# Weight-slot pairing of expert tiles, output-add semaphores split by tile parity, and the table columns that drive both

A Trainium2 kernel in raw Bass, reviewed for correctness before it was run.

## The reference

~~~python
import numpy as np
import jax
import jax.numpy as jnp
def _softmax(x, axis=-1):
    return jax.nn.softmax(x, axis=axis)
def _gelu(x):
    return jax.nn.gelu(x, approximate=True)
def _silu(x):
    return jax.nn.silu(x)
def _sigmoid(x):
    return jax.nn.sigmoid(x)
def _layernorm(x, axis=-1, eps=1e-05):
    m = jnp.mean(x, axis=axis, keepdims=True)
    v = jnp.var(x, axis=axis, keepdims=True)
    return (x - m) / jnp.sqrt(v + eps)
def _scatter_add(tgt, idx, src, axis=0):
    return tgt.at[idx].add(src)
def _segment_sum(src, seg, n):
    return jax.ops.segment_sum(src, seg, n)
kernel_name = 'mk_adaln_ffn_d1_seqx_r8_98e348'
def setup_inputs(seed: int=0):
    np.random.seed(seed)
    _w = jnp.asarray
    def _rec_inputs():
        import jax
        import jax.numpy as jnp
        _rk = jax.random.key(seed)
        x = -7.109e-05 + 0.9999 * jax.random.normal(jax.random.fold_in(_rk, 1), (128, 32, 256), jnp.float32)
        _lenS = 32 - jax.random.randint(jax.random.fold_in(_rk, 7), (128,), 0, max(1, 32 // 4) + 1, jnp.int32)
        _lenS2 = 32 - jax.random.randint(jax.random.fold_in(_rk, 8), (128,), 0, max(1, 32 // 4) + 1, jnp.int32)
        itok_B_1_198 = jax.random.randint(jax.random.fold_in(_rk, 11), (128,), 1, 199, jnp.int32)
        return (x, itok_B_1_198)
    x, itok_B_1_198 = _rec_inputs()
    def _L0_cond_setup():
        import jax, jax.numpy as jnp
        import numpy as np
        B, C, T = (128, 32, 256)
        S, D = (200, 32)
        key = jax.random.key(seed)
        k1, k2, k3 = jax.random.split(key, 3)
        x = jax.random.normal(k1, (B, C, T), dtype=jnp.float32)
        conditions = jax.random.randint(k2, (B,), 0, S, dtype=jnp.int64)
        weights = jax.random.normal(k3, (S, C, D), dtype=jnp.float32) / jnp.sqrt(jnp.float32(C))
        return {'x': x, 'conditions': conditions, 'weights': weights}
    _L0_cond_all = _L0_cond_setup()
    _L0_cond_in = {k: v for k, v in _L0_cond_all.items() if k in ('weights',)}
    del _L0_cond_all
    def _L0_ffn_setup():
        import jax, jax.numpy as jnp
        import numpy as np
        H, LAT, INTER, E, G, TOPK_G, TOP_K = (256, 128, 128, 32, 4, 2, 8)
        SHARED_INTER = 512
        ROUTED_SCALE = 2.5
        B, S = (2, 128)
        def relu2(x):
            return jnp.square(jax.nn.relu(x))
        key = jax.random.key(seed)
        ks = jax.random.split(key, 9)
        w = 0.02
        return {'hidden_states': jax.random.normal(ks[0], (B, S, H), jnp.float32), 'gate_w': jax.random.normal(ks[1], (E, H), jnp.float32) * w, 'gate_bias': jax.random.normal(ks[2], (E,), jnp.float32) * w, 'fc1_w': jax.random.normal(ks[3], (LAT, H), jnp.float32) * w, 'fc2_w': jax.random.normal(ks[4], (H, LAT), jnp.float32) * w, 'w1': jax.random.normal(ks[5], (E, INTER, LAT), jnp.float32) * w, 'w2': jax.random.normal(ks[6], (E, LAT, INTER), jnp.float32) * w, 'shared_up_w': jax.random.normal(ks[7], (SHARED_INTER, H), jnp.float32) * w, 'shared_down_w': jax.random.normal(ks[8], (H, SHARED_INTER), jnp.float32) * w}
    _L0_ffn_all = _L0_ffn_setup()
    _L0_ffn_in = {k: v for k, v in _L0_ffn_all.items() if k in ('gate_w', 'gate_bias', 'fc1_w', 'fc2_w', 'w1', 'w2', 'shared_up_w', 'shared_down_w')}
    del _L0_ffn_all
    return {'x': x, 'itok_B_1_198': itok_B_1_198, 'L0_cond_weights': _L0_cond_in['weights'], 'L0_ffn_gate_w': _L0_ffn_in['gate_w'], 'L0_ffn_gate_bias': _L0_ffn_in['gate_bias'], 'L0_ffn_fc1_w': _L0_ffn_in['fc1_w'], 'L0_ffn_fc2_w': _L0_ffn_in['fc2_w'], 'L0_ffn_w1': _L0_ffn_in['w1'], 'L0_ffn_w2': _L0_ffn_in['w2'], 'L0_ffn_shared_up_w': _L0_ffn_in['shared_up_w'], 'L0_ffn_shared_down_w': _L0_ffn_in['shared_down_w']}
def reference(x, itok_B_1_198, L0_cond_weights, L0_ffn_gate_w, L0_ffn_gate_bias, L0_ffn_fc1_w, L0_ffn_fc2_w, L0_ffn_w1, L0_ffn_w2, L0_ffn_shared_up_w, L0_ffn_shared_down_w):
    import jax
    import jax.numpy as jnp
    def _L0_cond_ref(x, conditions, weights):
        import jax, jax.numpy as jnp
        import numpy as np
        B, C, T = (128, 32, 256)
        S, D = (200, 32)
        w = weights[conditions]
        return jnp.einsum('bct,bcd->bdt', x, w)
    def _L0_ffn_ref(hidden_states, gate_w, gate_bias, fc1_w, fc2_w, w1, w2, shared_up_w, shared_down_w):
        import jax, jax.numpy as jnp
        import numpy as np
        H, LAT, INTER, E, G, TOPK_G, TOP_K = (256, 128, 128, 32, 4, 2, 8)
        SHARED_INTER = 512
        ROUTED_SCALE = 2.5
        B, S = (2, 128)
        def relu2(x):
            return jnp.square(jax.nn.relu(x))
        orig_shape = hidden_states.shape
        x = hidden_states.reshape(-1, H)
        T = x.shape[0]
        logits = jnp.einsum('th,eh->te', x.astype(jnp.float32), gate_w)
        scores = jax.nn.sigmoid(logits)
        sb = scores + gate_bias
        grp = sb.reshape(T, G, E // G)
        group_scores = jax.lax.top_k(grp, 2)[0].sum(-1)
        _, gidx = jax.lax.top_k(group_scores, TOPK_G)
        gmask = jax.nn.one_hot(gidx, G, dtype=sb.dtype).sum(1)
        masked = jnp.where(gmask[:, :, None] > 0, grp, -jnp.inf).reshape(T, E)
        _, topi = jax.lax.top_k(masked, TOP_K)
        wsel = jnp.take_along_axis(scores, topi, axis=1)
        wsel = wsel / wsel.sum(-1, keepdims=True) * ROUTED_SCALE
        cw = jnp.zeros((T, E), jnp.float32).at[jnp.arange(T)[:, None], topi].add(wsel)
        x_lat = x @ fc1_w.T
        h = relu2(jnp.einsum('tl,eil->eti', x_lat, w1))
        h = h * cw.T[:, :, None]
        y_lat = jnp.einsum('eti,eli->tl', h, w2)
        routed = y_lat @ fc2_w.T
        shared = relu2(x @ shared_up_w.T) @ shared_down_w.T
        return (shared + routed).reshape(orig_shape)
    x = x + _L0_ffn_ref(_L0_cond_ref(x, itok_B_1_198, L0_cond_weights), L0_ffn_gate_w, L0_ffn_gate_bias, L0_ffn_fc1_w, L0_ffn_fc2_w, L0_ffn_w1, L0_ffn_w2, L0_ffn_shared_up_w, L0_ffn_shared_down_w)
    return x
_drawn_inputs = setup_inputs
def setup_inputs(seed=0):
    import zlib
    import numpy as np
    out = dict(_drawn_inputs(seed))
    spreads = {}
    factors = {'L0_ffn_gate_w': 8.0,
     'L0_ffn_gate_bias': 8.0,
     'L0_ffn_fc1_w': 8.0,
     'L0_ffn_fc2_w': 8.0,
     'L0_ffn_w1': 8.0,
     'L0_ffn_w2': 8.0,
     'L0_ffn_shared_up_w': 8.0,
     'L0_ffn_shared_down_w': 8.0}
    for name, (base, spread) in spreads.items():
        noise = np.random.default_rng([zlib.crc32(name.encode()), seed]).standard_normal(out[name].shape)
        drawn = base * np.exp(spread * noise) if base else spread * noise
        out[name] = jnp.asarray(drawn.astype(out[name].dtype))
    for name, factor in factors.items():
        out[name] = (out[name] * factor).astype(out[name].dtype)
    return out
~~~

## The kernel before

This version passed the check below.

Parts that the change does not touch are left out, as marked.

~~~python
from contextlib import ExitStack
import concourse.bass as bass
from concourse import mybir
B, C, H = 128, 32, 256
EXPERTS, LAT, INTER = 32, 128, 128
GROUPS, TOP_GROUPS, TOP_K = 4, 2, 8
GROUP_SIZE = EXPERTS // GROUPS
SHARED = 512
ROUTED_SCALE = 2.5
P = 128
TOKENS = B * C
BANK = 512
BT = BANK // P
BLOCKS = TOKENS // BANK
TILES = TOKENS // P
BATCH_TILE = P // C
HALVES = H // P
UNIT = 2 * BANK
SHARED_CHUNKS = SHARED // P
SHARED_UNITS = BLOCKS * 2
X_RING = 7
XC_RING = 4
SPLIT_ORDER = [1, 2, 0, 3]
ROWS_RING = 8
S_RING = 4
BATCH_BLOCKS = [2, 2, 2, 1, 1]
BATCHES = len(BATCH_BLOCKS)
FIRST_BLOCK = [sum(BATCH_BLOCKS[:n]) for n in range(BATCHES + 1)]
BATCH_OF = [k for k, n in enumerate(BATCH_BLOCKS) for _ in range(n)]
FIRST_TILE = [BT * n for n in FIRST_BLOCK]
NT = [BT * n for n in BATCH_BLOCKS]
NB = max(NT)
SCORES_RING = 4
SLOTS = TOKENS * TOP_GROUPS
BIG_TILES = SLOTS // BANK
SMALL_TILES = GROUPS - 1
X_TILES = BIG_TILES + SMALL_TILES
ROWS_OF = [BT] * BIG_TILES + [BT * (GROUPS - 1 - n) // GROUPS for n in range(SMALL_TILES)]
SIZE = [P * n for n in ROWS_OF]
PARTS = [-(-n // 2) for n in ROWS_OF]
PARTS_TO = [sum(PARTS[:n]) for n in range(X_TILES + 1)]
ADDS_TO = [sum(ROWS_OF[:n]) for n in range(X_TILES + 1)]
REGION = TOKENS + BANK
DUMMY = GROUPS * REGION
ROWS = DUMMY + BANK
ID = LAT + EXPERTS
ROW = ID + 1
PAIRS = GROUP_SIZE // 2
SHIFT = float(1 << 20)
BIG = 1e38
TAKEN = -3e38
TINY = 1e-30
INVERSE_ROOT = float(0x5f1ffff9)
STEP_LESS, STEP_ALL = 0.703952009, 1.68191391
WARM_UP = 80
DMA = 16
UP0 = 0
DOWN0 = UP0 + HALVES * SHARED
GF = LAT + EXPERTS
GF0 = DOWN0 + SHARED_CHUNKS * H
FC2_0 = GF0 + HALVES * GF
SMALL = FC2_0 + H
REST = SMALL - GF0
K0 = 0
TRI0 = K0 + GROUPS * BLOCKS
TILE0 = TRI0 + GROUPS * GROUPS
FIRST0 = TILE0 + BIG_TILES * GROUPS
REGION0 = FIRST0 + BIG_TILES
SMALL0 = REGION0 + GROUPS
INDEX0 = SMALL0 + SMALL_TILES
TABLE_CONSTS = INDEX0 + GROUPS
T_ROW, T_GROUP, T_NEED = (n * X_TILES for n in range(3))
T_PAD = 3 * X_TILES
TABLE = T_PAD + GROUPS
def adaln_ffn(nc, x, cond, cond_w, gate_b, ids, pad_rows, region, table_consts, up_w, down_w, rest_w, experts_raw, out):
    f32, f32r, i32 = mybir.dt.float32, mybir.dt.float32r, mybir.dt.int32
    ALU, ACT, AX = mybir.AluOpType, mybir.ActivationFunctionType, mybir.AxisListType
    x_rows = x.rearrange("b c h -> (b c) h").rearrange("(n p) h -> p n h", p=P)
    out_rows = out[0:TOKENS, :].rearrange("(n p) h -> p n h", p=P)
    cond_dram = nc.dram_tensor("cond_dram", (B, C, C), f32).ap()
    rows_dram = nc.dram_tensor("rows_dram", (ROWS, ROW), f32).ap()
    w_dram = nc.dram_tensor("w_dram", (GROUPS, P, PAIRS, 2, 2, 2 * P), f32).ap()
    s_dram = nc.dram_tensor("s_dram", (S_RING, EXPERTS * BANK), f32).ap()
    with ExitStack() as ctx:
        def sb(name, shape, dt=f32):
            return ctx.enter_context(nc.sbuf_tensor(name, shape, dt))
        def sem(name):
            return ctx.enter_context(nc.semaphore(name))
        def sems(name, n):
            return [sem(f"{name}{i}") for i in range(n)]
        x_in = sb("x_in", [P, X_RING, BT, H])
        cond_bd = sb("cond_bd", [P, TILES, P])
        scale_ring = cond_bd[:, :, :].rearrange("q n d -> q (n d)").rearrange("q (u t) -> q u t", u=PAIRS)
        cond_sb = sb("cond_sb", [P, 1], i32)
        xc_hi = sb("xc_hi", [P, XC_RING, HALVES, BANK], f32r)
        xc_lo = sb("xc_lo", [P, XC_RING, HALVES, BANK], f32r)
        small_hi = sb("small_hi", [P, SMALL], f32r)
        small_lo = sb("small_lo", [P, SMALL], f32r)
        w_ring = sb("w_ring", [P, 2, PAIRS, 2, 2, 2 * P], f32r)
        scaled = sb("scaled", [P, 2, UNIT])
        act_full = sb("act_full", [P, 2, UNIT])
# ... lines 102 to 127 left out
        first, count, second, group_score, rank_at, low, high = (
            sb(n, [P, NB, GROUPS])
            for n in ("first", "count", "second", "group_score", "rank_at", "low", "high"))
        group_gt, group_eq = (sb(n, [P, NB, GROUPS, GROUPS]) for n in ("group_gt", "group_eq"))
        total = sb("total", [P, NB])
# ... lines 133 to 142 left out
        t_skip = sb("t_skip", [1, GROUPS])
        t_past = sb("t_past", [1, BIG_TILES, GROUPS])
        t_jump = sb("t_jump", [1, BIG_TILES, GROUPS])
        t_rest, t_rank = (sb(n, [1, GROUPS]) for n in ("t_rest", "t_rank"))
        t_over, t_same = (sb(n, [1, GROUPS, GROUPS]) for n in ("t_over", "t_same"))
        t_spare = sb("t_spare", [1, 1])
        t_place = sb("t_place", [1, SMALL_TILES])
        t_is, t_part = (sb(n, [1, SMALL_TILES, GROUPS]) for n in ("t_is", "t_part"))
        t_group = sb("t_group", [1, X_TILES])
        t_row = sb("t_row", [1, X_TILES])
        table = sb("table", [1, TABLE], i32)
        raw_up = scaled[:, 0, :]
        raw_down = scaled[:, 1, :]
        raw_rest = act_full[:, 0, 0:REST]
        raw_experts = res[:, :, :]
        cond_rows = routing[:, :, :].rearrange("q a c -> q (a c)")
        h_banks = ctx.enter_context(nc.psum_tensor("h_banks", [P, 2, UNIT], f32))
        y_banks = ctx.enter_context(nc.psum_tensor("y_banks", [P, UNIT], f32))
        t_banks = ctx.enter_context(nc.psum_tensor("t_banks", [P, 2, BANK], f32))
        rank_ps = t_banks[:, 0, 2 * GF:2 * GF + NB * GROUPS].rearrange("q (n g) -> q n g", g=GROUPS)
        count_ps = t_banks[:, 1, 2 * GF:2 * GF + GROUPS]
        gf_tiles = t_banks[:, :, 0:2 * GF].rearrange("q a (m c) -> q a m c", c=GF)
        x_loaded = sems("x_loaded", X_RING)
        cond_idx_loaded = sem("cond_idx_loaded")
        bias_loaded = sem("bias_loaded")
# ... lines 168 to 172 left out
        cond_gathered = sem("cond_gathered")
        cond_stored = sems("cond_stored", 2)
        cond_loaded = sems("cond_loaded", 2)
        shared_stored = sems("shared_stored", X_RING)
        w_stored = [sems(f"w_stored{slot}_", 2) for slot in range(2)]
        dummy_stored = sem("dummy_stored")
        out_zeroed = sem("out_zeroed")
        pads_stored = sem("pads_stored")
        rows_scattered = sem("rows_scattered")
        rows_loaded = sems("rows_loaded", ROWS_RING)
        w_loaded = [sems(f"w_loaded{slot}_", PAIRS) for slot in range(2)]
        s_stored = sems("s_stored", S_RING)
        scale_loaded = sems("scale_loaded", PAIRS)
        out_added = sem("out_added")
        const_step = sem("const_step")
        consts_ready = sem("consts_ready")
        cond_zeroed = sem("cond_zeroed")
        ids_ready = sem("ids_ready")
        xc_ready = sem("xc_ready")
        lat_ready = sem("lat_ready")
        up_ready = sem("up_ready")
        down_done = sem("down_done")
        rank_ready = sem("rank_ready")
        x_transposed = sem("x_transposed")
        s_transposed = sem("s_transposed")
        h_ready = sem("h_ready")
        experts_done = sem("experts_done")
        fc2_done = sem("fc2_done")
        table_loaded = sem("table_loaded")
        wt_hi = sem("wt_hi")
        w_hi = sem("w_hi")
        xc_hi_ready = sem("xc_hi_ready")
        lat_copied = sem("lat_copied")
# ... lines 206 to 235 left out
        def pair(t, i, u):
            return t[:, u % 2, :].rearrange("q (m t) -> q m t", m=2)[:, :, 0:SIZE[i]]
        def three(w_hi, w_lo, v_hi, v_lo):
            return ((w_hi, v_hi), (w_lo, v_hi), (w_hi, v_lo))
        def tiles_of(k):
# ... lines 241 to 244 left out
        def _(sp):
            sp.dma_start(cond_sb[:, :], cond.rearrange("(b a) -> b a", a=1)).then_inc(cond_idx_loaded, DMA)
            def load_x(b):
                sp.dma_start(x_in[:, b % X_RING, :, :], x_rows[:, BT * b:BT * (b + 1), :])\
                    .then_inc(x_loaded[b % X_RING], DMA)
            def load_raw(g):
                if g > 0:
                    sp.wait_ge(w_hi, 2 * g)
                    sp.wait_ge(w_lo, 2 * g)
                sp.dma_start(raw_experts, experts_raw[g]).then_inc(raw_loaded, DMA)
            sp.dma_start(raw_rest, rest_w).then_inc(rest_loaded, DMA)
# ... lines 256 to 291 left out
            def store_split(g):
                for w in range(2):
                    sp.wait_ge(w_hi, 2 * g + w + 1)
                    sp.wait_ge(w_lo, 2 * g + w + 1)
                    sp.dma_start(w_dram[SPLIT_ORDER[g], :, :, w], w_ring[:, g % 2, :, w].bitcast(f32)).then_inc(w_stored[g % 2][w], DMA)
            def next_x(b):
                sp.wait_ge(shared_stored[b % X_RING], DMA)
# ... lines 299 to 306 left out
            store_shared(2)
            store_split(2)
            load_raw(3)
            store_shared(3)
            store_shared(4)
            row_of, group_of, need_of = [], [], []
            def load_rows(i):
                row_of.append(sp.value_load(table[0:1, T_ROW + i:T_ROW + i + 1], min_val=0, max_val=DUMMY))
                if i >= ROWS_RING:
                    sp.wait_ge(out_added, ADDS_TO[i - ROWS_RING + 1] * DMA)
                src = rows_dram[bass.ds(row_of[i], SIZE[i]), :].rearrange("(p j) c -> p j c", j=ROWS_OF[i])
                sp.dma_start(tile_rows[:, i % ROWS_RING, 0:ROWS_OF[i], :], src)\
                    .then_inc(rows_loaded[i % ROWS_RING], DMA)
            def read_group(i):
                group_of.append(sp.value_load(table[0:1, T_GROUP + i:T_GROUP + i + 1], min_val=0, max_val=GROUPS - 1))
                need_of.append(sp.value_load(table[0:1, T_NEED + i:T_NEED + i + 1], min_val=0, max_val=1))
            def load_weights(i, u):
                if i >= 2:
                    sp.wait_ge(experts_done, PAIRS * (i - 2) + u + 1)
                src = w_dram[bass.ds(group_of[i], 1), :, u].rearrange("a p w h c -> (a p) w h c")
                sp.dma_start(w_ring[:, i % 2, u].bitcast(f32), src, cond=need_of[i]).then_inc(w_loaded[i % 2][u], DMA)
            def load_scale(i, u):
                if i > 0:
                    sp.wait_ge(scaled_ready, PAIRS * (i - 1) + u + 1)
                if u == 0:
                    sp.wait_ge(s_stored[i % S_RING], (i // S_RING + 1) * DMA)
                of_group = s_dram[i % S_RING, 0:EXPERTS * SIZE[i]].rearrange("(g n) -> g n", g=GROUPS)
                src = of_group[bass.ds(group_of[i], 1), 2 * u * SIZE[i]:(2 * u + 2) * SIZE[i]]
                sp.dma_start(scale_ring[:, u, 0:2 * SIZE[i]], src.to_broadcast([P, 2 * SIZE[i]]))\
                    .then_inc(scale_loaded[u], DMA)
            sp.wait_ge(ends_ready, 1)
            for g in range(GROUPS):
                pad = sp.value_load(table[0:1, T_PAD + g:T_PAD + g + 1], min_val=g * REGION,
                                    max_val=g * REGION + TOKENS)
                sp.dma_start(rows_dram[bass.ds(pad, BANK), :], pad_rows).then_inc(pads_stored, DMA)
            def splits_stored(slot):
                for w in range(2):
                    sp.wait_ge(w_stored[slot][w], GROUPS // 2 * DMA)
            store_shared(5)
            sp.wait_ge(table_ready, 1)
            read_group(0)
            splits_stored(0)
            for u in range(PAIRS):
                load_weights(0, u)
            store_split(3)
            sp.wait_ge(pads_stored, GROUPS * DMA)
            sp.wait_ge(dummy_stored, DMA)
            sp.wait_ge(rows_scattered, scatters(BATCHES - 1))
            load_rows(0)
            load_rows(1)
            store_shared(6)
            for u in range(PAIRS):
                load_scale(0, u)
            read_group(1)
            splits_stored(1)
            for u in range(PAIRS):
                load_weights(1, u)
            for i in range(2, 4):
                load_rows(i)
            store_shared(7)
            for i in range(X_TILES):
                for u in range(PAIRS):
                    if u == 3 and i + 4 < X_TILES:
                        load_rows(i + 4)
                    if i + 1 < X_TILES:
                        if u == 0 and i > 0:
                            read_group(i + 1)
                        load_scale(i + 1, u)
                        if i > 0:
                            load_weights(i + 1, u)
            sp.wait_ge(out_added, ADDS_TO[X_TILES] * DMA)
        @block.gpsimd
        def _(pool):
            pool.memset(zero[:, :], 0.0).then_inc(const_step, 1)
            pool.memset(ident[:, :], 0.0).then_inc(const_step, 1)
            pool.memset(before[:, :, :], 0.0).then_inc(const_step, 1)
            pool.memset(tri[:, :], 0.0).then_inc(const_step, 1)
            pool.wait_ge(const_step, 4)
            pool.affine_select(out=ident[:, :], in_=ident[:, :], compare_op=ALU.not_equal, fill=1.0, base=0,
                               pattern=[[-1, P]], channel_multiplier=1).then_inc(consts_ready, 1)
            pool.wait_ge(cond_idx_loaded, DMA)
            pool.indirect_dma_start(
                cond_rows, None, cond_w.rearrange("s c d -> s (c d)"),
                bass.IndirectOffsetOnAxis(ap=cond_sb[:, 0:1], axis=0)).then_inc(cond_gathered, DMA)
            pool.memset(cond_bd[:, :, :], 0.0).then_inc(cond_zeroed, 1)
            pool.affine_select(out=before[:, :, :], in_=before[:, :, :], compare_op=ALU.is_ge, fill=1.0, base=0,
                               pattern=[[-1, GROUPS], [1, GROUPS]], channel_multiplier=0).then_inc(consts_ready, 1)
            pool.affine_select(out=tri[:, :], in_=tri[:, :], compare_op=ALU.is_ge, fill=1.0, base=0,
                               pattern=[[-1, P]], channel_multiplier=1).then_inc(consts_ready, 1)
            pool.memset(ones[:, :], 1.0).then_inc(consts_ready, 1)
            def set_ids(k):
                if k == 0:
                    pool.wait_ge(consts_loaded, 3 * DMA)
                pool.tensor_copy(payload[:, tiles_of(k), ID:ROW].bitcast(i32), ids_sb[:, tiles_of(k)].unsqueeze(2))\
                    .then_inc(ids_ready, 1)
            def scatter(k):
                pool.wait_ge(ids_ready, k + 1)
                pool.wait_ge(lat_copied, FIRST_BLOCK[k + 1])
                pool.wait_ge(s_ready, k + 1)
                pool.wait_ge(idx_ready, k + 1)
                for n in range(FIRST_TILE[k], FIRST_TILE[k + 1]):
                    if n == FIRST_TILE[k] + BT and k < 2:
                        pool.wait_ge(rows_scattered, TOP_GROUPS * n * DMA)
                    for which in range(TOP_GROUPS):
                        pool.indirect_dma_start(
                            rows_dram, bass.IndirectOffsetOnAxis(ap=slot_idx[:, which, n:n + 1], axis=0),
                            payload[:, n, :], None).then_inc(rows_scattered, DMA)
            for k in range(BATCHES):
                set_ids(k)
            for k in range(BATCHES):
                scatter(k)
            for b in range(BLOCKS):
                if b >= BLOCKS - X_RING:
                    pool.wait_ge(shared_stored[b % X_RING], (b // X_RING + 1) * DMA)
            pool.wait_ge(out_zeroed, 2 * DMA)
            for i in range(X_TILES):
                pool.wait_ge(rows_loaded[i % ROWS_RING], (i // ROWS_RING + 1) * DMA)
                if i > 0:
                    pool.wait_ge(out_added, ADDS_TO[i] * DMA)
                for j in range(ROWS_OF[i]):
                    if j % 2 == 0:
                        pool.wait_ge(res_ready, PARTS_TO[i] + j // 2 + 1)
                    pool.indirect_dma_start(
                        out, bass.IndirectOffsetOnAxis(ap=tile_rows[:, i % ROWS_RING, j, ID:ROW].bitcast(i32), axis=0),
                        res[:, i % 2, j * H:(j + 1) * H], None, compute_op=ALU.add).then_inc(out_added, DMA)
        @block.tensor
        def _(pe):
            pe.wait_ge(consts_ready, 1)
            for _ in range(WARM_UP):
                pe.transpose(y_banks[:, 0:P], ident[:, :], ident[:, :])
            turn = [0]
            slot_user = {}
            gates, ranks = [0], [0]
            def take_slot(kind, n):
# ... lines 441 to 446 left out
                slot_of[kind, n] = s
                return s
            def project(b):
                pe.wait_ge(x_loaded[b % X_RING], (b // X_RING + 1) * DMA)
# ... lines 451 to 536 left out
            def transpose_x(i):
                pe.wait_ge(rows_loaded[i % ROWS_RING], (i // ROWS_RING + 1) * DMA)
                pe.wait_ge(s_t_copied, min(i + 2, X_TILES) if i > 0 else 1)
                for j in range(ROWS_OF[i]):
                    last = pe.transpose(t_banks[:, 0, j * P:(j + 1) * P], tile_rows[:, i % ROWS_RING, j, 0:LAT], ident[:, :])
                last.then_inc(x_transposed, 1)
            def transpose_s(i):
                pe.wait_ge(s_rows_ready, i + 1)
                if i == 0:
                    pe.wait_ge(lat_copied, BLOCKS)
                    pe.wait_ge(scores_ready, BLOCKS)
                    pe.wait_ge(rank_read, BATCHES)
                else:
                    pe.wait_ge(x_hi_ready, max(1, i - 1))
                    pe.wait_ge(x_lo_ready, max(1, i - 1))
                if i == 2:
                    pe.wait_ge(s_t_copied, 2)
                pe.transpose(t_banks[0:ROWS_OF[i] * EXPERTS, 0, 0:P],
                             s_rows[:, i % 2, 0:ROWS_OF[i], :].rearrange("q j e -> q (j e)"),
                             ident[:, :])\
                    .then_inc(s_transposed, 1)
            def experts_up(i, u):
                if u == 0:
                    pe.wait_ge(x_hi_ready, i + 1)
                    pe.wait_ge(x_lo_ready, i + 1)
                if i < 2:
                    pe.wait_ge(w_hi, 2 * (GROUPS - 1 + i))
                    pe.wait_ge(w_lo, 2 * (GROUPS - 1 + i))
                pe.wait_ge(w_loaded[i % 2][u], (i // 2 + 1) * DMA)
                s = take_slot("e", PAIRS * i + u)
                for m in range(2):
                    e = slice(m * P, (m + 1) * P)
                    terms = three(w_ring[:, i % 2, u, 0, 0, e], w_ring[:, i % 2, u, 0, 1, e],
                                  x_hi[:, i % 2, 0:SIZE[i]], x_lo[:, i % 2, 0:SIZE[i]])
                    for n, (w, v) in enumerate(terms):
                        last = pe.matmul(h_banks[:, s, m * BANK:m * BANK + SIZE[i]], w, v, start=n == 0, stop=n == 2)
                last.then_inc(h_ready, 1)
            def experts_down(i, u):
                unit = unit_of(i, u)
                if u == 0:
                    if i >= 2:
                        pe.wait_ge(y_hi_ready, i - 1)
                        pe.wait_ge(y_lo_ready, i - 1)
                    else:
                        pe.wait_ge(shared_added, BLOCKS)
                pe.wait_ge(act_hi_ready, unit + 1)
                y = y_banks[:, (i % 2) * BANK:(i % 2) * BANK + SIZE[i]]
                for n in range(3):
                    if n == 2:
                        pe.wait_ge(act_lo_ready, unit + 1)
                    for m in range(2):
                        e = slice(m * P, (m + 1) * P)
                        w = w_ring[:, i % 2, u, 1, 1 if n == 1 else 0, e]
                        v = (act_lo if n == 2 else act_hi)[:, u % 2, m * BANK:m * BANK + SIZE[i]]
                        last = pe.matmul(y, w, v, start=u == 0 and n == 0 and m == 0,
                                         stop=u == PAIRS - 1 and n == 2 and m == 1)
                last.then_inc(experts_done, 1)
            def fc2(i, part):
                if part == 0:
                    pe.wait_ge(y_hi_ready, i + 1)
                    pe.wait_ge(y_lo_ready, i + 1)
                if i == 0 and part == 0:
                    pe.wait_ge(table_ready, 1)
                else:
                    pe.wait_ge(res_ready, PARTS_TO[i] + part)
                for m in range(min(2, ROWS_OF[i] - 2 * part)):
                    cols = slice((2 * part + m) * P, (2 * part + m + 1) * P)
                    terms = three(y_hi[:, cols], y_lo[:, cols],
                                  small_hi[:, FC2_0:FC2_0 + H], small_lo[:, FC2_0:FC2_0 + H])
                    for n, (v, w) in enumerate(terms):
                        last = pe.matmul(t_banks[:, 1, m * H:(m + 1) * H], v, w, start=n == 0, stop=n == 2)
                last.then_inc(fc2_done, 1)
# ... lines 609 to 684 left out
        def _(act):
            def round_small(loaded, dst, src):
                act.wait_ge(loaded, DMA)
                act.activation(dst, src, ACT.Copy).then_inc(wt_hi, 1)
            act.wait_ge(const_step, 1)
            act.activation(table_load[:, :], zero[:, :], ACT.Sigmoid).then_inc(table_loaded, 1)
# ... lines 691 to 719 left out
            def round_weights(g):
                act.wait_ge(raw_loaded, (g + 1) * DMA)
                for w in range(2):
                    if g >= 2:
                        act.wait_ge(w_stored[g % 2][w], DMA)
                    act.activation(w_ring[:, g % 2, :, w, 0, :], raw_experts[:, w, :].rearrange("q (u c) -> q u c", u=PAIRS), ACT.Copy).then_inc(w_hi, 1)
            def square(i, u):
                n = PAIRS * i + u
                unit = unit_of(i, u)
                act.wait_ge(scaled_ready, n + 1)
                if n >= 2:
                    act.wait_ge(experts_done, n - 1)
                else:
                    act.wait_ge(down_done, SHARED_UNITS - 1 + n)
# ... lines 734 to 736 left out
            def round_x(i):
                act.wait_ge(x_transposed, i + 1)
                if i >= 2:
                    act.wait_ge(h_ready, PAIRS * (i - 1))
                act.activation(x_hi[:, i % 2, 0:SIZE[i]], t_banks[:, 0, 0:SIZE[i]], ACT.Copy).then_inc(x_hi_ready, 1)
            def gather_s(i):
                act.wait_ge(rows_loaded[i % ROWS_RING], (i // ROWS_RING + 1) * DMA)
                if i >= 2:
                    act.wait_ge(s_transposed, i - 1)
                act.activation(s_rows[:, i % 2, 0:ROWS_OF[i], :], tile_rows[:, i % ROWS_RING, 0:ROWS_OF[i], LAT:ID],
                               ACT.Copy).then_inc(s_rows_ready, 1)
            def copy_s(i):
                act.wait_ge(s_transposed, i + 1)
                if i >= 2:
                    act.wait_ge(s_stored[(i - 2) % S_RING], ((i - 2) // S_RING + 1) * DMA)
                act.activation(s_t[0:ROWS_OF[i] * EXPERTS, i % 2, 0:P], t_banks[0:ROWS_OF[i] * EXPERTS, 0, 0:P],
                               ACT.Copy).then_inc(s_t_copied, 1)
            def store_s(i):
                act.wait_ge(s_t_copied, i + 1)
                dst = s_dram[i % S_RING, 0:EXPERTS * SIZE[i]].rearrange("(e j t) -> j e t", e=EXPERTS, t=P)
                act.dma_start(dst, s_t[0:ROWS_OF[i] * EXPERTS, i % 2, 0:P]).then_inc(s_stored[i % S_RING], DMA)
            def round_y(i):
                act.wait_ge(experts_done, PAIRS * (i + 1))
                if i > 0:
                    act.wait_ge(fc2_done, PARTS_TO[i])
                act.activation(y_hi[:, 0:SIZE[i]], y_banks[:, (i % 2) * BANK:(i % 2) * BANK + SIZE[i]], ACT.Copy)\
                    .then_inc(y_hi_ready, 1)
            def copy_res(i, part):
                act.wait_ge(fc2_done, PARTS_TO[i] + part + 1)
                if i >= 2 and part == 0:
                    act.wait_ge(out_added, ADDS_TO[i - 1] * DMA)
                n = min(2, ROWS_OF[i] - 2 * part) * H
                act.activation(res[:, i % 2, part * BANK:part * BANK + n], t_banks[:, 1, 0:n], ACT.Copy)\
                    .then_inc(res_ready, 1)
            round_projection(0)
            round_projection(1)
            round_small(up_loaded, small_hi[:, UP0:DOWN0], raw_up)
            round_small(down_loaded, small_hi[:, DOWN0:GF0], raw_down)
            latent_and_scores(0)
            round_weights(0)
# ... lines 777 to 852 left out
        def _(dve):
            def rest_of_small(c, dst, src, hi):
                dve.wait_ge(wt_hi, c + 1)
                dve.tensor_tensor(dst, src, hi.bitcast(f32), ALU.subtract).then_inc(wt_lo, 1)
            def rest_of_projection(b):
                dve.wait_ge(xc_hi_ready, b + 1)
# ... lines 859 to 875 left out
            def rest_of_weights(g):
                for w in range(2):
                    dve.wait_ge(w_hi, 2 * g + w + 1)
                    dve.tensor_tensor(w_ring[:, g % 2, :, w, 1, :],
                                       raw_experts[:, w, :].rearrange("q (u c) -> q u c", u=PAIRS),
                                       w_ring[:, g % 2, :, w, 0, :].bitcast(f32), ALU.subtract).then_inc(w_lo, 1)
            steps = [0]
            def step(instruction):
# ... lines 884 to 921 left out
            def pick_groups(k):
# ... lines 923 to 936 left out
                dve.tensor_scalar(chosen[:, tiles_of(k), :].rearrange("q n g -> q (n g)"), per_group(count[:, 0:NT[k], :]),
                                  TOP_GROUPS - 0.5, None, ALU.is_lt).then_inc(chosen_ready, 1)
                step(dve.tensor_scalar(per_group(count[:, 0:NT[k], :]), per_group(count[:, 0:NT[k], :]), TOP_GROUPS - 0.5, -BIG,
                                       ALU.is_gt, ALU.mult))
# ... lines 941 to 962 left out
            def combine_weights(k):
# ... lines 964 to 970 left out
                dve.scalar_tensor_tensor(cw[:, 0:NT[k], :], work[:, 0:NT[k], :], ROUTED_SCALE,
                                         total[:, 0:NT[k]].unsqueeze(2).to_broadcast([P, NT[k], EXPERTS]),
                                         ALU.mult, ALU.mult).then_inc(cw_ready, 1)
            def roots(k):
                dve.wait_ge(cw_ready, k + 1)
# ... lines 976 to 1001 left out
            def slot_of_token(k):
# ... lines 1003 to 1010 left out
                step(dve.tensor_scalar(slot_idx[:, 0, tiles_of(k)], at[:, 0, 0:NT[k]], SHIFT, None, ALU.add))
                dve.tensor_scalar(slot_idx[:, 1, tiles_of(k)], at[:, 1, 0:NT[k]], -SHIFT, None, ALU.add).then_inc(idx_ready, 1)
                steps_done()
            def tile_table():
                def consts(first_column, shape):
                    n = 1
                    for s in shape:
# ... lines 1018 to 1065 left out
                steps_done()
                step(dve.tensor_reduce(t_row[:, BIG_TILES:X_TILES], t_is[:, :, :], AX.X, ALU.add))
                steps_done()
                step(dve.tensor_scalar(t_row[:, BIG_TILES:X_TILES], t_row[:, BIG_TILES:X_TILES], float(DUMMY), None,
                                       ALU.add))
                step(dve.tensor_tensor(t_tri[:, :, :], t_n[:, :].unsqueeze(1).to_broadcast([1, GROUPS, GROUPS]),
                                       consts(TRI0, (GROUPS, GROUPS)), ALU.mult))
                step(dve.tensor_scalar(t_skip[:, :], t_n[:, :], -float(BANK), float(REGION), ALU.mult, ALU.add))
                steps_done()
                step(dve.tensor_reduce(t_end[:, :], t_tri[:, :, :], AX.X, ALU.add))
                steps_done()
                every = [1, BIG_TILES, GROUPS]
                step(dve.tensor_tensor(t_past[:, :, :], consts(TILE0, (BIG_TILES, GROUPS)),
                                       t_end[:, :].unsqueeze(1).to_broadcast(every), ALU.is_ge))
                steps_done()
                step(dve.tensor_reduce(t_group[:, 0:BIG_TILES], t_past[:, :, :], AX.X, ALU.add))
                step(dve.tensor_tensor(t_jump[:, :, :], t_past[:, :, :],
                                       t_skip[:, :].unsqueeze(1).to_broadcast(every), ALU.mult))
                steps_done()
                step(dve.tensor_reduce(t_row[:, 0:BIG_TILES], t_jump[:, :, :], AX.X, ALU.add))
                step(dve.tensor_scalar(t_group[:, :], t_group[:, :], float(GROUPS - 1), None, ALU.min))
                steps_done()
                step(dve.tensor_tensor(t_row[:, 0:BIG_TILES], t_row[:, 0:BIG_TILES], consts(FIRST0, (BIG_TILES,)),
                                       ALU.add))
                step(dve.tensor_scalar(table[:, T_GROUP:T_GROUP + X_TILES], t_group[:, :], 1.0, None, ALU.mult))
                step(dve.tensor_tensor(table[:, T_NEED:T_NEED + 2], t_group[:, 0:2],
                                       consts(INDEX0, (GROUPS,))[:, 0:GROUPS:GROUPS - 1], ALU.not_equal))
                step(dve.tensor_tensor(table[:, T_NEED + 2:T_NEED + X_TILES], t_group[:, 2:X_TILES],
                                       t_group[:, 0:X_TILES - 2], ALU.not_equal))
                steps_done()
                dve.tensor_scalar(table[:, T_ROW:T_ROW + X_TILES], t_row[:, :], float(DUMMY), None, ALU.min)\
                    .then_inc(table_ready, 1)
            def relu_and_scale(i, u):
                n = PAIRS * i + u
                dve.wait_ge(h_ready, n + 1)
                dve.wait_ge(scale_loaded[u], (i + 1) * DMA)
                dve.wait_ge(act_full_ready, unit_of(i, u) - 1)
                h = h_banks[:, slot_of["e", n], :].rearrange("q (m t) -> q m t", m=2)[:, :, 0:SIZE[i]]
                scale = scale_ring[:, u, 0:2 * SIZE[i]].rearrange("q (m t) -> q m t", m=2)
                dve.scalar_tensor_tensor(pair(scaled, i, u), h, 0.0, scale, ALU.max, ALU.mult).then_inc(scaled_ready, 1)
            def rest_of_x(i):
                dve.wait_ge(x_hi_ready, i + 1)
# ... lines 1108 to 1214 left out
def kernel(x, itok_B_1_198, L0_cond_weights, L0_ffn_gate_w, L0_ffn_gate_bias, L0_ffn_fc1_w, L0_ffn_fc2_w,
           L0_ffn_w1, L0_ffn_w2, L0_ffn_shared_up_w, L0_ffn_shared_down_w):
    import numpy as np
    import concourse.bacc as bacc
    from concourse.bass_utils import run_bass_kernel_spmd
    def by_partition(w, n):
        return np.asarray(w).T.reshape(n, P, -1).transpose(1, 0, 2).reshape(P, -1)
    gate_and_fc1 = np.concatenate([np.asarray(L0_ffn_fc1_w), np.asarray(L0_ffn_gate_w)], axis=0)
    rest_w = np.concatenate([by_partition(gate_and_fc1, HALVES), by_partition(L0_ffn_fc2_w, 1)], axis=1)
    experts = np.stack([np.asarray(L0_ffn_w1), np.asarray(L0_ffn_w2)])
    experts = experts.reshape(2, GROUPS, GROUP_SIZE, P, P).transpose(1, 4, 0, 2, 3)
    ids = np.arange(TOKENS, dtype=np.int32).reshape(TILES, P).T
    pad_rows = np.zeros((BANK, ROW), np.int32)
    pad_rows[:, ID] = TOKENS + np.arange(BANK, dtype=np.int32)
    group = np.arange(GROUPS)
    tile = np.array([n // 2 if n % 2 == 0 else BIG_TILES - 1 - n // 2 for n in range(BIG_TILES)])
    table_consts = np.concatenate([
        np.tile(BANK * (np.arange(BLOCKS) + 1), GROUPS), (group[None, :] <= group[:, None]).reshape(-1),
        np.repeat(tile, GROUPS), BANK * tile, REGION * group, np.arange(SMALL_TILES), group]).astype(np.float32)[None, :]
    given = {"x": x, "cond": np.asarray(itok_B_1_198).astype(np.int32), "cond_w": L0_cond_weights,
             "gate_b": L0_ffn_gate_bias, "ids": ids, "pad_rows": pad_rows.view(np.float32),
             "region": np.broadcast_to((REGION * group).astype(np.float32), (P, GROUPS)), "table_consts": table_consts,
             "up_w": by_partition(L0_ffn_shared_up_w, HALVES),
             "down_w": by_partition(L0_ffn_shared_down_w, SHARED_CHUNKS), "rest_w": rest_w,
             "experts_raw": experts.reshape(GROUPS, P, 2, GROUP_SIZE * P)[SPLIT_ORDER]}
    nc = bacc.Bacc("TRN2", target_bir_lowering=False, num_devices=1)
    arrays, args = {}, {}
    for name, value in given.items():
        a = np.ascontiguousarray(value)
        arrays[f"in_{name}"] = a
        args[name] = nc.dram_tensor(f"in_{name}", a.shape, mybir.dt.from_np(a.dtype), kind="ExternalInput").ap()
    out = nc.dram_tensor("out_x", (TOKENS + BANK, H), mybir.dt.float32, kind="ExternalOutput").ap()
    adaln_ffn(nc, **args, out=out)
    result = run_bass_kernel_spmd(nc, [arrays], core_ids=[0])
    return result.results[0]["out_x"][0:TOKENS].reshape(B, C, H)
~~~

## The change

Big tiles are reordered so that two consecutive tiles normally belong to the same expert group and share one slot of `w_ring`, with the slots changing hands every two tiles. The accumulating scatters into `out` are counted on two semaphores, one for even tiles and one for odd. The second tile of a pair may then start its adds while the first tile's adds are still in flight, if both tiles are of one group. The decision is made on the device: the tile table gains a column with the count of even adds that each odd tile must await, and the pool engine waits on that loaded value.

~~~diff
--- before.py
+++ after.py
@@ -38,9 +38,13 @@
 ROWS_OF = [BT] * BIG_TILES + [BT * (GROUPS - 1 - n) // GROUPS for n in range(SMALL_TILES)]
 SIZE = [P * n for n in ROWS_OF]
 PARTS = [-(-n // 2) for n in ROWS_OF]
 PARTS_TO = [sum(PARTS[:n]) for n in range(X_TILES + 1)]
-ADDS_TO = [sum(ROWS_OF[:n]) for n in range(X_TILES + 1)]
+SLOT = [n // 2 % 2 for n in range(BIG_TILES)] + [n % 2 for n in range(SMALL_TILES)]
+BEFORE = [max((m for m in range(n) if SLOT[m] == SLOT[n]), default=None) for n in range(X_TILES)]
+USES = [SLOT[:n + 1].count(SLOT[n]) for n in range(X_TILES)]
+def adds_to(n, parity):
+    return sum(ROWS_OF[m] for m in range(n) if m % 2 == parity)
 REGION = TOKENS + BANK
 DUMMY = GROUPS * REGION
 ROWS = DUMMY + BANK
 ID = LAT + EXPERTS
@@ -67,12 +71,15 @@
 FIRST0 = TILE0 + BIG_TILES * GROUPS
 REGION0 = FIRST0 + BIG_TILES
 SMALL0 = REGION0 + GROUPS
 INDEX0 = SMALL0 + SMALL_TILES
-TABLE_CONSTS = INDEX0 + GROUPS
+LEAST0 = INDEX0 + GROUPS
+MORE0 = LEAST0 + BIG_TILES // 2
+TABLE_CONSTS = MORE0 + BIG_TILES // 2
 T_ROW, T_GROUP, T_NEED = (n * X_TILES for n in range(3))
 T_PAD = 3 * X_TILES
-TABLE = T_PAD + GROUPS
+T_ADDS = T_PAD + GROUPS
+TABLE = T_ADDS + BIG_TILES // 2
 def adaln_ffn(nc, x, cond, cond_w, gate_b, ids, pad_rows, region, table_consts, up_w, down_w, rest_w, experts_raw, out):
     f32, f32r, i32 = mybir.dt.float32, mybir.dt.float32r, mybir.dt.int32
     ALU, ACT, AX = mybir.AluOpType, mybir.ActivationFunctionType, mybir.AxisListType
     x_rows = x.rearrange("b c h -> (b c) h").rearrange("(n p) h -> p n h", p=P)
@@ -149,8 +156,9 @@
         t_place = sb("t_place", [1, SMALL_TILES])
         t_is, t_part = (sb(n, [1, SMALL_TILES, GROUPS]) for n in ("t_is", "t_part"))
         t_group = sb("t_group", [1, X_TILES])
         t_row = sb("t_row", [1, X_TILES])
+        t_other = sb("t_other", [1, BIG_TILES // 2])
         table = sb("table", [1, TABLE], i32)
         raw_up = scaled[:, 0, :]
         raw_down = scaled[:, 1, :]
         raw_rest = act_full[:, 0, 0:REST]
@@ -182,9 +190,9 @@
         rows_loaded = sems("rows_loaded", ROWS_RING)
         w_loaded = [sems(f"w_loaded{slot}_", PAIRS) for slot in range(2)]
         s_stored = sems("s_stored", S_RING)
         scale_loaded = sems("scale_loaded", PAIRS)
-        out_added = sem("out_added")
+        out_added = sems("out_added", 2)
         const_step = sem("const_step")
         consts_ready = sem("consts_ready")
         cond_zeroed = sem("cond_zeroed")
         ids_ready = sem("ids_ready")
@@ -312,20 +320,21 @@
             row_of, group_of, need_of = [], [], []
             def load_rows(i):
                 row_of.append(sp.value_load(table[0:1, T_ROW + i:T_ROW + i + 1], min_val=0, max_val=DUMMY))
                 if i >= ROWS_RING:
-                    sp.wait_ge(out_added, ADDS_TO[i - ROWS_RING + 1] * DMA)
+                    sp.wait_ge(out_added[i % 2], adds_to(i - ROWS_RING + 1, i % 2) * DMA)
                 src = rows_dram[bass.ds(row_of[i], SIZE[i]), :].rearrange("(p j) c -> p j c", j=ROWS_OF[i])
                 sp.dma_start(tile_rows[:, i % ROWS_RING, 0:ROWS_OF[i], :], src)\
                     .then_inc(rows_loaded[i % ROWS_RING], DMA)
             def read_group(i):
                 group_of.append(sp.value_load(table[0:1, T_GROUP + i:T_GROUP + i + 1], min_val=0, max_val=GROUPS - 1))
                 need_of.append(sp.value_load(table[0:1, T_NEED + i:T_NEED + i + 1], min_val=0, max_val=1))
             def load_weights(i, u):
-                if i >= 2:
-                    sp.wait_ge(experts_done, PAIRS * (i - 2) + u + 1)
+                if BEFORE[i] is not None:
+                    sp.wait_ge(experts_done, PAIRS * BEFORE[i] + u + 1)
                 src = w_dram[bass.ds(group_of[i], 1), :, u].rearrange("a p w h c -> (a p) w h c")
-                sp.dma_start(w_ring[:, i % 2, u].bitcast(f32), src, cond=need_of[i]).then_inc(w_loaded[i % 2][u], DMA)
+                sp.dma_start(w_ring[:, SLOT[i], u].bitcast(f32), src, cond=need_of[i])\
+                    .then_inc(w_loaded[SLOT[i]][u], DMA)
             def load_scale(i, u):
                 if i > 0:
                     sp.wait_ge(scaled_ready, PAIRS * (i - 1) + u + 1)
                 if u == 0:
@@ -358,10 +367,8 @@
             for u in range(PAIRS):
                 load_scale(0, u)
             read_group(1)
             splits_stored(1)
-            for u in range(PAIRS):
-                load_weights(1, u)
             for i in range(2, 4):
                 load_rows(i)
             store_shared(7)
             for i in range(X_TILES):
@@ -371,11 +378,11 @@
                     if i + 1 < X_TILES:
                         if u == 0 and i > 0:
                             read_group(i + 1)
                         load_scale(i + 1, u)
-                        if i > 0:
-                            load_weights(i + 1, u)
-            sp.wait_ge(out_added, ADDS_TO[X_TILES] * DMA)
+                        load_weights(i + 1, u)
+            for parity in range(2):
+                sp.wait_ge(out_added[parity], adds_to(X_TILES, parity) * DMA)
         @block.gpsimd
         def _(pool):
             pool.memset(zero[:, :], 0.0).then_inc(const_step, 1)
             pool.memset(ident[:, :], 0.0).then_inc(const_step, 1)
@@ -418,18 +425,26 @@
             for b in range(BLOCKS):
                 if b >= BLOCKS - X_RING:
                     pool.wait_ge(shared_stored[b % X_RING], (b // X_RING + 1) * DMA)
             pool.wait_ge(out_zeroed, 2 * DMA)
+            pool.wait_ge(table_ready, 1)
+            adds_of_even = [None] + [pool.value_load(table[0:1, T_ADDS + n:T_ADDS + n + 1], min_val=DMA,
+                                                     max_val=adds_to(2 * n + 1, 0) * DMA)
+                                     for n in range(1, BIG_TILES // 2)]
             for i in range(X_TILES):
                 pool.wait_ge(rows_loaded[i % ROWS_RING], (i // ROWS_RING + 1) * DMA)
-                if i > 0:
-                    pool.wait_ge(out_added, ADDS_TO[i] * DMA)
+                if 1 < i < BIG_TILES and i % 2 == 1:
+                    pool.wait_ge(out_added[0], adds_of_even[i // 2])
+                elif i > 0:
+                    for parity in range(2):
+                        if adds_to(i, parity) > 0:
+                            pool.wait_ge(out_added[parity], adds_to(i, parity) * DMA)
                 for j in range(ROWS_OF[i]):
                     if j % 2 == 0:
                         pool.wait_ge(res_ready, PARTS_TO[i] + j // 2 + 1)
                     pool.indirect_dma_start(
                         out, bass.IndirectOffsetOnAxis(ap=tile_rows[:, i % ROWS_RING, j, ID:ROW].bitcast(i32), axis=0),
-                        res[:, i % 2, j * H:(j + 1) * H], None, compute_op=ALU.add).then_inc(out_added, DMA)
+                        res[:, i % 2, j * H:(j + 1) * H], None, compute_op=ALU.add).then_inc(out_added[i % 2], DMA)
         @block.tensor
         def _(pe):
             pe.wait_ge(consts_ready, 1)
             for _ in range(WARM_UP):
@@ -558,16 +573,16 @@
             def experts_up(i, u):
                 if u == 0:
                     pe.wait_ge(x_hi_ready, i + 1)
                     pe.wait_ge(x_lo_ready, i + 1)
-                if i < 2:
-                    pe.wait_ge(w_hi, 2 * (GROUPS - 1 + i))
-                    pe.wait_ge(w_lo, 2 * (GROUPS - 1 + i))
-                pe.wait_ge(w_loaded[i % 2][u], (i // 2 + 1) * DMA)
+                if BEFORE[i] is None:
+                    pe.wait_ge(w_hi, 2 * (GROUPS - 1 + SLOT[i]))
+                    pe.wait_ge(w_lo, 2 * (GROUPS - 1 + SLOT[i]))
+                pe.wait_ge(w_loaded[SLOT[i]][u], USES[i] * DMA)
                 s = take_slot("e", PAIRS * i + u)
                 for m in range(2):
                     e = slice(m * P, (m + 1) * P)
-                    terms = three(w_ring[:, i % 2, u, 0, 0, e], w_ring[:, i % 2, u, 0, 1, e],
+                    terms = three(w_ring[:, SLOT[i], u, 0, 0, e], w_ring[:, SLOT[i], u, 0, 1, e],
                                   x_hi[:, i % 2, 0:SIZE[i]], x_lo[:, i % 2, 0:SIZE[i]])
                     for n, (w, v) in enumerate(terms):
                         last = pe.matmul(h_banks[:, s, m * BANK:m * BANK + SIZE[i]], w, v, start=n == 0, stop=n == 2)
                 last.then_inc(h_ready, 1)
@@ -585,9 +600,9 @@
                     if n == 2:
                         pe.wait_ge(act_lo_ready, unit + 1)
                     for m in range(2):
                         e = slice(m * P, (m + 1) * P)
-                        w = w_ring[:, i % 2, u, 1, 1 if n == 1 else 0, e]
+                        w = w_ring[:, SLOT[i], u, 1, 1 if n == 1 else 0, e]
                         v = (act_lo if n == 2 else act_hi)[:, u % 2, m * BANK:m * BANK + SIZE[i]]
                         last = pe.matmul(y, w, v, start=u == 0 and n == 0 and m == 0,
                                          stop=u == PAIRS - 1 and n == 2 and m == 1)
                 last.then_inc(experts_done, 1)
@@ -763,9 +778,9 @@
                     .then_inc(y_hi_ready, 1)
             def copy_res(i, part):
                 act.wait_ge(fc2_done, PARTS_TO[i] + part + 1)
                 if i >= 2 and part == 0:
-                    act.wait_ge(out_added, ADDS_TO[i - 1] * DMA)
+                    act.wait_ge(out_added[i % 2], adds_to(i - 1, i % 2) * DMA)
                 n = min(2, ROWS_OF[i] - 2 * part) * H
                 act.activation(res[:, i % 2, part * BANK:part * BANK + n], t_banks[:, 1, 0:n], ACT.Copy)\
                     .then_inc(res_ready, 1)
             round_projection(0)
@@ -1087,12 +1102,25 @@
                 steps_done()
                 step(dve.tensor_tensor(t_row[:, 0:BIG_TILES], t_row[:, 0:BIG_TILES], consts(FIRST0, (BIG_TILES,)),
                                        ALU.add))
                 step(dve.tensor_scalar(table[:, T_GROUP:T_GROUP + X_TILES], t_group[:, :], 1.0, None, ALU.mult))
-                step(dve.tensor_tensor(table[:, T_NEED:T_NEED + 2], t_group[:, 0:2],
+                step(dve.tensor_tensor(table[:, T_NEED:T_NEED + 4:2], t_group[:, 0:4:2],
                                        consts(INDEX0, (GROUPS,))[:, 0:GROUPS:GROUPS - 1], ALU.not_equal))
-                step(dve.tensor_tensor(table[:, T_NEED + 2:T_NEED + X_TILES], t_group[:, 2:X_TILES],
-                                       t_group[:, 0:X_TILES - 2], ALU.not_equal))
+                step(dve.tensor_tensor(t_other[:, :], t_group[:, 1:BIG_TILES:2], t_group[:, 0:BIG_TILES:2], ALU.not_equal))
+                step(dve.tensor_tensor(table[:, T_NEED + 4:T_NEED + BIG_TILES:2], t_group[:, 4:BIG_TILES:2],
+                                       t_group[:, 1:BIG_TILES - 3:2], ALU.not_equal))
+                step(dve.tensor_tensor(table[:, T_NEED + BIG_TILES:T_NEED + BIG_TILES + 2],
+                                       t_group[:, BIG_TILES:BIG_TILES + 2],
+                                       t_group[:, BIG_TILES - 3:BIG_TILES:2], ALU.not_equal))
+                step(dve.tensor_tensor(table[:, T_NEED + BIG_TILES + 2:T_NEED + X_TILES],
+                                       t_group[:, BIG_TILES + 2:X_TILES], t_group[:, BIG_TILES:BIG_TILES + 1],
+                                       ALU.not_equal))
+                steps_done()
+                step(dve.tensor_scalar(table[:, T_NEED + 1:T_NEED + BIG_TILES:2], t_other[:, :], 1.0, None, ALU.mult))
+                step(dve.tensor_tensor(t_other[:, :], t_other[:, :], consts(MORE0, (BIG_TILES // 2,)), ALU.mult))
+                steps_done()
+                step(dve.tensor_tensor(table[:, T_ADDS:T_ADDS + BIG_TILES // 2], t_other[:, :],
+                                       consts(LEAST0, (BIG_TILES // 2,)), ALU.add))
                 steps_done()
                 dve.tensor_scalar(table[:, T_ROW:T_ROW + X_TILES], t_row[:, :], float(DUMMY), None, ALU.min)\
                     .then_inc(table_ready, 1)
             def relu_and_scale(i, u):
@@ -1226,12 +1254,14 @@
     ids = np.arange(TOKENS, dtype=np.int32).reshape(TILES, P).T
     pad_rows = np.zeros((BANK, ROW), np.int32)
     pad_rows[:, ID] = TOKENS + np.arange(BANK, dtype=np.int32)
     group = np.arange(GROUPS)
-    tile = np.array([n // 2 if n % 2 == 0 else BIG_TILES - 1 - n // 2 for n in range(BIG_TILES)])
+    tile = np.array([n // 4 * 2 + n % 2 if SLOT[n] == 0 else BIG_TILES - 1 - n // 4 * 2 - n % 2 for n in range(BIG_TILES)])
+    least = np.array([max(adds_to(2 * n, 0), 1) * DMA for n in range(BIG_TILES // 2)])
+    more = np.array([adds_to(2 * n + 1, 0) * DMA for n in range(BIG_TILES // 2)]) - least
     table_consts = np.concatenate([
         np.tile(BANK * (np.arange(BLOCKS) + 1), GROUPS), (group[None, :] <= group[:, None]).reshape(-1),
-        np.repeat(tile, GROUPS), BANK * tile, REGION * group, np.arange(SMALL_TILES), group]).astype(np.float32)[None, :]
+        np.repeat(tile, GROUPS), BANK * tile, REGION * group, np.arange(SMALL_TILES), group, least, more]).astype(np.float32)[None, :]
     given = {"x": x, "cond": np.asarray(itok_B_1_198).astype(np.int32), "cond_w": L0_cond_weights,
              "gate_b": L0_ffn_gate_bias, "ids": ids, "pad_rows": pad_rows.view(np.float32),
              "region": np.broadcast_to((REGION * group).astype(np.float32), (P, GROUPS)), "table_consts": table_consts,
              "up_w": by_partition(L0_ffn_shared_up_w, HALVES),
~~~

## The check

The check is the build for the chip, then a run in the instruction-level simulator with its race detector on. The run must end, and the outputs must be finite and agree with the reference within bounds. The ways it can end:

A. it passes
B. a data race: two accesses to the same memory (SBUF, PSUM or DRAM) that nothing orders, a PSUM bank conflict among them
C. a semaphore race: a wait that different increments can meet, or an increment or clear that is not ordered with a wait and can change what the wait sees
D. deadlock or hang: instructions wait on each other for ever, whether the build finds the cycle, the simulator stops, or the run times out
E. NaN or inf turns up in an output or on the way
F. wrong values: finite, but they differ from the reference by more than the check allows
G. a read of memory that was never written or still holds another tile's data, or an access out of bounds
H. the build refuses the kernel: no space, an operand or instruction that the hardware rules do not allow, or a check of the builder such as low-precision accumulation
I. the chip stops the program with an error

## The review, before the run

**Ordering of adds into `out`.** This is the largest risk. The Trainium skill's page "DMA: Bandwidth & Descriptors" says an accumulating DMA reads and later writes its destination, so an overlapping access in between is lost.
- An even tile waits for every earlier add of both parities.
- An odd tile 2n+1 waits only for `adds_of_even[i // 2]`. That is 64n when `t_other` is 0, and 64(n+1) when the groups differ.
- Tile 2n-1 was already awaited before tile 2n issued, so only tile 2n can be in flight.
- With equal groups the two tiles cover different rows of one region, so their token ids are disjoint. Among the big tiles, pad ids occur only in a group's last one.
- Tile 1 and tiles 16 to 18 take the full wait.

**Counts on `out_added`.**
- `copy_res(i)` waits `adds_to(i - 1, i % 2)`, which includes tile i-2, the last user of `res[:, i % 2]`.
- `load_rows(i)` waits `adds_to(i - 7, i % 2)`, which includes tile i-8.
- Tile i-6, the next one on that semaphore, issues only after tile i-8 is complete. Later increments therefore cannot stand in for missing ones.
- The final SP waits cover both totals.

**Weight slots.** `SLOT` is 0,0,1,1,… then 0,1,0.
- `BEFORE` is None,0,None,2,1,4,3,…, with 16→13, 17→15 and 18→16. `USES` is 1,2,1,2,3,4,3,4,….
- `load_weights` waits `PAIRS * BEFORE[i] + u + 1`, so `experts_down` of the slot's last user is done before the overwrite.
- Each `w_loaded` increment is consumed before the next is issued.

**Need flags.**
- Columns 0 and 2 compare with groups 0 and 3, which the last splits left in the slots.
- Odd columns compare within the pair. Columns 4,6,…,14 compare with 1,3,…,11.
- Columns 16 and 17 compare with 13 and 15, and column 18 with 16. All agree with `BEFORE`.

**Host constants.** `tile` gives 0,1,15,14,2,3,13,12,…,6,7,9,8, a permutation. `least` and `more` are appended in the order of `LEAST0` and `MORE0`. Values read lie between 64 and 512, inside the bounds given.

**Deadlock.**
- SP now waits for `experts_done` of (i,u) before loading odd tile i+1's pair u.
- `experts_up(i+1, u)` needs that load, so PE must issue `experts_down(i, u)` first. The unseen PE loop may run at most three units ahead.
- `h_banks` and the activation buffers have two slots, so a lead of about two is natural.
- Scales and weights of tile i are issued one loop trip earlier, so nothing closes a cycle.

**A lost implicit order.**
- `raw_experts` aliases `res`. `experts_up(1, …)` used to wait for all eight `w_lo`, and now only tile 2 does.
- `copy_res(0)` must still follow the DVE read in `rest_of_weights(3)`.
- It does: `store_split(3)` makes SP wait for `w_hi` and `w_lo` to reach 8 before `load_rows(0)`, and all work on tile 0 depends on those rows.
- Slot 1 is overwritten only after `splits_stored(1)`.

**DVE table code.**
- `t_other` is read for the need flags and then multiplied in place with no wait between. This is a same-engine write after read, as the passing code already does with `count` in `pick_groups`.
- The RAW steps have `steps_done()`.
- Unsynchronised writes to `table` are disjoint, and the interleaved odd columns come after a wait.
- The last `steps_done()` precedes `table_ready`, on which the pool waits before its loads.

**Numerics.** Small integers in fp32 convert exactly to int32. Only the order of adds changes.

**Build.** About 128 more bytes per partition, one more semaphore and seven live pool registers. The free SBUF is not visible.

The least trusted place is `pool.wait_ge(out_added[0], adds_of_even[i // 2])`, a wait on a loaded value, together with the overlapping scatters it permits. The parent already runs four unordered scatters per tile, so disjoint rows are accepted.

A 77%, B 6%, C 4%, D 5%, E 0.5%, F 2%, G 0.5%, H 4%, I 1%

Forecast: A

## The result

The version passed the check. It also gave the right result on a Trainium2 chip.

## An earlier try

An earlier version of this change failed with a semaphore race:

~~~text
SemaphoreRace: Pool (I-2565) waits for semaphore $158 out_added0 >= 16, which can be met by Pool (I-2552) (incremented it to 16) and also by Pool (I-2562) (incremented it to 64): on hardware the wait may pass after either.
~~~

From that version to this one:

~~~diff
--- before.py
+++ after.py
@@ -421,23 +421,24 @@
             for k in range(BATCHES):
                 set_ids(k)
             for k in range(BATCHES):
                 scatter(k)
             for b in range(BLOCKS):
                 if b >= BLOCKS - X_RING:
                     pool.wait_ge(shared_stored[b % X_RING], (b // X_RING + 1) * DMA)
             pool.wait_ge(out_zeroed, 2 * DMA)
             pool.wait_ge(table_ready, 1)
-            adds_of_even = [pool.value_load(table[0:1, T_ADDS + n:T_ADDS + n + 1], min_val=DMA,
-                                            max_val=adds_to(2 * n + 1, 0) * DMA) for n in range(BIG_TILES // 2)]
+            adds_of_even = [None] + [pool.value_load(table[0:1, T_ADDS + n:T_ADDS + n + 1], min_val=DMA,
+                                                     max_val=adds_to(2 * n + 1, 0) * DMA)
+                                     for n in range(1, BIG_TILES // 2)]
             for i in range(X_TILES):
                 pool.wait_ge(rows_loaded[i % ROWS_RING], (i // ROWS_RING + 1) * DMA)
-                if i < BIG_TILES and i % 2 == 1:
+                if 1 < i < BIG_TILES and i % 2 == 1:
                     pool.wait_ge(out_added[0], adds_of_even[i // 2])
                 elif i > 0:
                     for parity in range(2):
                         if adds_to(i, parity) > 0:
                             pool.wait_ge(out_added[parity], adds_to(i, parity) * DMA)
                 for j in range(ROWS_OF[i]):
                     if j % 2 == 0:
                         pool.wait_ge(res_ready, PARTS_TO[i] + j // 2 + 1)
                     pool.indirect_dma_start(
~~~

## Which parts matter

Each of these was run through the same check:

- the change without its part at lines 562 to 589 (from `if i < 2:`) of the kernel before: deadlocked ("DeadlockException: Deadlock detected! / simulate(): machine quiescent with 5 timeline(s) still parked — deadlock: /   core 0 I-2542: parked on SemWait { wait: SyncWait { sync_type: semaphore, id: 187, ant_name: Some("res_ready"), wait_mode: sem_ge_imm, wait_value: Some(1), wait_reg: None }, receive_overhead_ns: 8 }")

## Why

**The loaded wait on `out_added[0]`.** The earlier try decides this place. `BIG_TILES` is 16 and each big tile issues four adds of 16, so every even big tile raises the semaphore by 64. The table value is 64n for equal groups and 64(n+1) for different ones, except that `max(adds_to(2 * n, 0), 1) * DMA` gives 16 at n = 0.

The earlier try read that 16 for tile 1. Every other wait on this semaphore is for 64 or more, so the reported wait for 16 is tile 1's. Tile 0's four adds may all be in flight then, and any of them can bring the count to 16. The tool names the increments to 16 and to 64.

The present version reads the column only for n ≥ 1, under `if 1 < i < BIG_TILES and i % 2 == 1:`. Tile 1 takes the full wait for 64. For n ≥ 1 the smaller value, 64n, has already been reached: before tile 2n's first add, the same engine waited `pool.wait_ge(out_added[parity], adds_to(i, parity) * DMA)`. The larger value needs all of tile 2n's adds. Neither value falls between adds in flight.

**Overlapping adds.** Only tiles 2n and 2n+1 can overlap, because every even tile waits for both parities. Overlap is allowed only when `t_other` is 0, so both tiles read different rows of one group's region and their tokens differ. A token has two groups, so a column that always held `least` could let two adds to one output row overlap. Not run.

**Two semaphores instead of one.** `copy_res` waits `out_added[i % 2]` for `adds_to(i - 1, i % 2)`, which counts tile i-2 and nothing later. On one semaphore, with tiles 2 and 3 in flight, the parent's wait for 192 in `copy_res(4)` could be met partly by tile 3's adds. Tile 2's half of `res` would then be overwritten too early. Not run.

**Weight slots.** `SLOT` begins 0, 0, 1, 1. The SP loads and the PE reads must use the same map, and the left-out run shows what happens when the PE keeps the old one.
- PE, old code: `experts_up(1, 0)` waits `w_loaded[1][0]` ≥ 16.
- SP, new code: tile 1's load raises `w_loaded[0]`. The first load that raises `w_loaded[1][0]` is `load_weights(2, 0)`, in loop trip 1.
- In that trip `load_scale(2, 0)` stands before it and waits `scaled_ready` ≥ 5.
- The fifth increment comes from `relu_and_scale(1, 0)`, which needs the fifth `h_ready`, which `experts_up(1, 0)` gives.

So PE waits for SP and SP, through DVE, waits for PE. The report names a wait for `res_ready` ≥ 1, so no `copy_res` had completed. That wait is written both in the pool's tile 0 and in `fc2(0, 1)`, and the message names no engine; its number I-2542, just below the earlier try's first add I-2552, suggests the pool's. Why tile 0's result was stuck as well depends on the PE and ACT loops, which are left out.

With the PE part in place, `w_loaded[SLOT[i]][u], USES[i] * DMA` counts 1, 2, 1, 2, as the loads do.

**Need flags.** Each comparison must name the slot's last user. Even columns 4 to 14 compare with odd columns 1 to 11, columns 16 and 17 with 13 and 15, and column 18 with 16, which agrees with `BEFORE`. A wrong partner could skip a needed load and leave another group's weights in place. Not run.

**Not settled.** The runs do not test the need flags, the `copy_res` wait or the group comparison one at a time. Whether other inputs would exercise other branches of the table is not shown either.

## On a chip

The Trainium skill's "DMA: Bandwidth & Descriptors" says that nothing holds the bytes between an accumulating DMA's read and its write, so the newly overlapped adds rest on disjoint token ids, which are data. This version also gave the right result on a Trainium2 chip; inputs with other group sizes are not shown.

## The review in hindsight

The forecast was right. The deciding step was to order the adds tile by tile: "Tile 2n-1 was already awaited before tile 2n issued, so only tile 2n can be in flight", with equal groups giving disjoint rows. The slot map and the counts on `w_loaded` were also worked out with numbers, and the left-out run confirms that the PE and SP sides depend on each other there.

There is one real gap. The review put least trust in the wait on `adds_of_even[i // 2]`, yet never said why its value is safe as a semaphore wait. It noted that 64n is the smaller value and that an even tile waits for every earlier add, but did not join the two: the pool engine had already seen 64n before tile 2n's adds were issued. It listed "Tile 1 and tiles 16 to 18 take the full wait" without a reason. For tile 1 the reason stands in the host code: `max(adds_to(2 * n, 0), 1) * DMA` gives 16 at n = 0, a count inside tile 0's four adds. Working out that entry would have shown what the guard `1 < i` is for, and that the entry is no longer read.

The deadlock question was left at "a lead of about two is natural", since the PE loop is left out. The passing run closes it.

## What to carry to other kernels

When a wait value is computed at run time, list every value it can take. Check that an earlier wait has already seen it, that it needs every increment that can be in flight, or that the increments it does not need are issued only after the ones it needs in full are complete; otherwise a value in between can be met by different DMAs, which the simulator reported here as a semaphore race. When buffers are given a new slot map, change loader, waiter and reader together, because one side left on the old map can wait for a load that stands behind its own work.
